# A change to a kernel

A Trainium2 kernel in raw Bass for eight cores. Each change is traced through the code before it is run; then its result is given, and at the end why.

## The inputs

From the reference program:

~~~python
kernel_name = 'mk_xattn_seq_d2_seqx_r4_d8e294'
~~~

The reference program's inputs, by name, type and shape, before any split over the cores:

~~~text
x: float32 [8, 256, 512]
ctx_2048: float32 [8, 256, 512]
L0_xattn_Wq: float32 [32, 256]
L0_xattn_bq: float32 [32]
L0_xattn_Wk: float32 [32, 256]
L0_xattn_bk: float32 [32]
L0_xattn_Wv: float32 [256, 256]
L0_xattn_bv: float32 [256]
L1_xattn_ln1_w: float32 [512]
L1_xattn_ln1_b: float32 [512]
L1_xattn_ln2_w: float32 [512]
L1_xattn_ln2_b: float32 [512]
L1_xattn_maa_x: float32 [512]
L1_xattn_maa_w1: float32 [512, 160]
L1_xattn_maa_w2: float32 [5, 32, 512]
L1_xattn_maa_stack: float32 [1, 5, 512]
L1_xattn_time_decay: float32 [512]
L1_xattn_td_w1: float32 [512, 64]
L1_xattn_td_w2: float32 [64, 512]
L1_xattn_u: float32 [32, 16, 1]
L1_xattn_Wr: float32 [512, 512]
L1_xattn_Wk: float32 [512, 512]
L1_xattn_Wv: float32 [512, 512]
L1_xattn_Wg: float32 [512, 512]
L1_xattn_Wo: float32 [512, 512]
L1_xattn_gn_w: float32 [512]
L1_xattn_gn_b: float32 [512]
L1_xattn_ffn_maa_k: float32 [512]
L1_xattn_ffn_maa_r: float32 [512]
L1_xattn_Wfk: float32 [512, 512]
L1_xattn_Wfr: float32 [512, 512]
L1_xattn_Wfv: float32 [512, 512]
~~~

## The kernel

This version passes the check below. Parts that the changes do not touch are left out, as marked.

~~~python
from contextlib import ExitStack
import concourse.bass as bass
from concourse import mybir
ALU = mybir.AluOpType
ACT = mybir.ActivationFunctionType
AX_X, AX_XY = mybir.AxisListType.X, mybir.AxisListType.XY
F32 = mybir.dt.float32
NCORES = 8
P = 128
TOK, E = 256, 512
NH = 2
T = TOK // NH
# ... lines 13 to 15 left out
SL = E // P
G = D // SL
DM, DD = 32, 64
NMIX = 5
MIX_K, MIX_W, MIX_V, MIX_R, MIX_G = range(NMIX)
# ... lines 21 to 34 left out
VECS = ["ln1_w", "ln1_b", "maa_x", "time_decay", "u", "gn_w", "gn_b", "ln2_w", "ln2_b", "ffn_k", "ffn_r"]
# ... lines 36 to 48 left out
AT = {use: i for i, use in enumerate(FRONT)}
FILLS = {"load": 12, "shift": 4, "h": 2}
_INS = ["wqk", "bqk", "ctx", "x", "wv", "consts", "heads", "state", "maa_w1", "maa_w2", "td_w1", "td_w2",
        "Wv", "Wk", "Wr", "Wg", "Wo", "Wfk", "Wfr", "Wfv"]
def xattn_rwkv_kernel(nc, io, out_dram):
    with ExitStack() as ctx:
        def sb(name, *shape):
            return ctx.enter_context(nc.sbuf_tensor(name, list(shape), F32))
        def sem(name):
            return ctx.enter_context(nc.semaphore(name))
# ... lines 59 to 72 left out
        w_proj = {n: sb(n, P, SL, SL, P) for n in ["Wr", "Wk", "Wv", "Wg", "Wfk"]}
# ... lines 74 to 76 left out
        vecs = {n: consts[:, VEC0 + i * SL:VEC0 + (i + 1) * SL] for i, n in enumerate(VECS)}
# ... lines 78 to 81 left out
        eps_col = sb("eps_col", P, 1)
        half_neg = sb("half_neg", P, 1)
# ... lines 84 to 92 left out
        x_res = sb("x_res", P, NH, E)
# ... lines 94 to 100 left out
        xx = xm[MIX_G]
# ... lines 102 to 114 left out
        ln2_stat, ln2_mv, ln2_var, ln2_rstd = sb("ln2_stat", P, NH, 6), sb("ln2_mv", P, NH, 2), sb("ln2_var", P, NH), sb("ln2_rstd", P, NH)
        ln2_neg_mean, ln2_shift = sb("ln2_neg_mean", P, 1), sb("ln2_shift", P, 1)
        xn2 = xn
        xc, sx2 = xa, sx
        xk2, xr2 = ctx_in[:, :, :].rearrange("p a (c t) -> p (a c) t", t=TOK), x_in[:, :, :].rearrange("p a (c t) -> p (a c) t", t=TOK)
# ... lines 120 to 126 stand in the diff
        decay_bank = (bank[5], bank[1])
        var_of, rstd_of = xcT_bank[:, 0:T], xcT_bank[:, T:2 * T]
        fr_bank, fv_bank = (bank[0], xcT_bank), (bank[5], bank[1])
        fk_bank = (bank[2], bank[7], bank[3], bank[4])
        shift_bank = wo_bank
# ... lines 132 to 147 left out
        w_landed = {n: sem(f"{n}_landed") for n in ["Wv", "Wk", "Wr", "Wg", "Wo", "Wfk", "Wfr", "Wfv"]}
# ... lines 149 to 154 left out
        scores_filled, max_ready, exp_ready, sum_inv_ready = sem("scores_filled"), sem("max_ready"), sem("exp_ready"), sem("sum_inv_ready")
        attn_ready, attnT_filled = sem("attn_ready"), sem("attnT_filled")
        attnT_ready = [sem(f"attnT{n}_ready") for n in range(NT)]
# ... lines 158 to 164 stand in the diff
        mixed = [sem(f"mixed{f}") for f in range(NMIX)]
        xm_ready = [sem(f"xm{f}_ready") for f in range(NMIX)]
        slot_filled, slot_mixed, xv_ready = sem("slot_filled"), sem("slot_mixed"), sem("xv_ready")
# ... lines 168 to 177 left out
        bonus_cross_ready, r_mod_ready = sem("bonus_cross_ready"), sem("r_mod_ready")
        sq_ready, var_filled, gstd_ready, grstd_ready = (sem(n) for n in ["sq_ready", "var_filled", "gstd_ready", "grstd_ready"])
        weighted, normed, gated, wo_filled, x1_ready = (sem(n) for n in ["weighted", "normed", "gated", "wo_filled", "x1_ready"])
# ... lines 181 to 187 stand in the diff
            "stat2_ready", "mv2_ready", "lvar2_ready", "lrstd2_ready", "xn2_ready"])
        fk1_filled = sem("fk1_filled")
        xcT_filled, xc_ready, sx2_ready, xk2_ready, xr2_ready = (sem(n) for n in ["xcT_filled", "xc_ready", "sx2_ready", "xk2_ready", "xr2_ready"])
# ... lines 191 to 197 left out
        def drained(h, use):
            if use == "k":
                return k_second_ready, KEYS_READY[h]
            if use == "v":
                return v_ready, SL + 1
            if h == 0 and use in ("v0", "v1", "v2", "v3"):
                return v_ready, int(use[1]) + 1
            if use == "m2":
                return (xm_ready[MIX_V], 1) if h > 0 else (slot_mixed, SL)
            if use == "td2" and h == 0:
                return rate_ready, 1
            if use == "td2s":
                return rate_ready, SL
            s, per = DRAINED[use]
            return s, (h + 1) * per
        def front_bank(h, use):
            return bank[FRONT_BANKS[h, use]]
        def filled(h, use):
            return AT[h, use] + 1
# ... lines 217 to 233 left out
        def _(sp):
# ... lines 235 to 253 left out
            load(w_proj["Wg"][:], io["Wg"], w_landed["Wg"])
# ... lines 255 to 262 left out
            for h in range(NH):
                for c, cols in enumerate(FV_COLS):
                    sp.wait_ge(out_ready, h * len(FV_COLS) + c + 1)
                    sp.dma_start(out_dram[toks(h), cols], x_res[:, h, cols]).then_inc(out_stored, 16)
# ... lines 267 to 270 left out
        def _(pe):
# ... lines 272 to 320 left out
            def claim(h, use):
                ps = FRONT_BANKS[h, use]
                before = [u for u in FRONT[:AT[h, use]] if FRONT_BANKS[u] == ps]
# ... lines 324 to 326 left out
            def front_xnT(h):
# ... lines 328 to 331 left out
                last.then_inc(front_filled, 1)
            def front_w1_first():
# ... lines 334 to 338 left out
                last.then_inc(front_filled, 1)
            def front_w1(h):
# ... lines 341 to 344 left out
                last.then_inc(front_filled, 1)
            def mix(h, *group):
                pe.wait_ge(ha_ready, h + 1)
                ps = [slots(claim(h, f"m{f}")) for f in group]
                for s in range(SL):
                    for f, of in zip(group, ps):
                        lo = f * DM % P
                        w2, hid = maa_w2a, h_a
                        early = (h, f) == (0, MIX_V) and s in VALUE_SLOT_BANK
                        into = bank[VALUE_SLOT_BANK[s]][:, 0:T] if early else of[:, s, :]
                        last = mm(into, w2[lo:lo + DM, s, :], hid[lo:lo + DM, toks(h)], start=True, stop=True)
                        if early:
                            last.then_inc(slot_filled, 1)
                        if s == SL - 1:
                            last.then_inc(front_filled, 1)
            def first_values():
                for s in range(SL):
                    pe.wait_ge(values_centred, s + 1)
                    pe.wait_ge(xv_ready, s + 1)
                    for o in range(SL):
                        ps = claim(0, f"v{o}") if s == 0 else front_bank(0, f"v{o}")
                        for slot, b in VALUE_SLOT_BANK.items():
                            if s == 0 and b == FRONT_BANKS[0, f"v{o}"]:
                                pe.wait_ge(slot_mixed, slot + 1)
# ... lines 369 to 375 stand in the diff
                x = xm[MIX_V] if (h, f) == (1, MIX_G) else xm[f]
# ... lines 377 to 384 stand in the diff
                for to in range(G):
                    last = mm(ps[H * to:H * (to + 1), :], ident[:, H * g:H * (g + 1)], v_sb[:, :, toks(0)], start=True, stop=True)
                last.then_inc(front_filled, 1)
            def td_hidden(h):
                pe.wait_ge(xm_ready[MIX_W], h + 1)
                ps = claim(h, "td1")
                mixing_input = xx if h == 0 else xx1
                for s in range(SL):
                    mm(ps[0:DD, 0:T], td_w1[:, s, :], xm[MIX_W][:, s, :], start=(s == 0), stop=(s == SL - 1))
                    last = mm(ps[DD:DD + DM, 0:T], maa_w1[:, s, P:NMIX * DM], mixing_input[:, s, :], start=(s == 0), stop=(s == SL - 1))
                last.then_inc(front_filled, 1)
            def first_decay():
                pe.wait_ge(tw_ready, 1)
                ps = slots(claim(0, "td2"))
                mm(ps[:, 0, :], td_w2[:, 0, :], tw[:, toks(0)], start=True, stop=True).then_inc(front_filled, 1)
            def decay_and_gate(h):
                pe.wait_ge(tw_ready, h + 1)
                use, slots_of = ("td2s", range(1, SL)) if h == 0 else ("td2", range(SL))
                ps, of_gate = slots(claim(h, use)), slots(claim(h, "m4"))
                for s in range(SL):
                    if s in slots_of:
                        decay = mm(ps[:, s, :], td_w2[:, s, :], tw[:, toks(h)], start=True, stop=True)
                        if s == SL - 1:
                            decay.then_inc(front_filled, 1)
                    last = mm(of_gate[:, s, :], maa_w2b[:, s, :], h_b[:, toks(h)], start=True, stop=True)
                last.then_inc(front_filled, 1)
            def wkv_bonus(h):
                pe.wait_ge(w_heads, 16)
                pe.wait_ge(v_ready, SL + 1)
                pe.wait_ge(bonus_cross_ready, h + 1)
                for s in range(SL):
                    last = mm(head_bank[:, 0:T + HT], head_sum, bonus[:, s, :], start=(s == 0), stop=(s == SL - 1))
                last.then_inc(bonus_filled, 1)
# ... lines 418 to 434 left out
            def head_variance(h):
                for s in range(SL):
                    pe.wait_ge(sq_ready, h * SL + s // PAIR * PAIR + PAIR)
                    last = mm(var_of, head_mean, sq[:, s, toks(h)], start=(s == 0), stop=(s == SL - 1))
                last.then_inc(var_filled, 1)
            def token_sum(ps, x, w, slots_of, first, last, cols=slice(0, E)):
                for s in slots_of:
                    done = mm(ps[:, cols], x[:, s], w[:, s, cols], start=(first and s == slots_of[0]), stop=(last and s == slots_of[-1]))
# ... lines 443 to 449 stand in the diff
            def back_bias(h, slots_of, cols=slice(0, E)):
                pe.wait_ge(w_landed["Wo"], 16)
                pe.wait_ge(gate_b_ready, SL)
                token_sum(wo_bank, gate_b[:, :, toks(h)], w_tok["Wo"], slots_of, False, False, cols)
            def back_wo(h):
                for s in range(SL):
                    pe.wait_ge(normed, SL + s + 1 if h > 0 else SL)
                    last = mm(wo_bank[:, :], yw[:, s, toks(h)], w_tok["Wo"][:, s, :], start=False, stop=(s == SL - 1))
                last.then_inc(wo_filled, 1)
            def back_xcT(h):
                pe.wait_ge(xn2_ready, h + 1)
                for s in range(SL):
                    last = nc.tensor.transpose(slots(xcT_bank)[:, s, :], xn2[:, h, s * P:(s + 1) * P], ident)
# ... lines 463 to 469 stand in the diff
            def back_fk(outs):
# ... lines 471 to 477 stand in the diff
                if outs[-1] == SL - 1:
                    last.then_inc(front_filled, 1)
            def back_fk_by_slot():
                for s in range(SL):
                    pe.wait_ge(xk2_ready, SL + s + 1)
                    for o in range(SL):
                        if s == 0 and o == 0:
                            pe.wait_ge(relu_ready, 1)
                        last = mm(fk_bank[o][:, 0:T], w_proj["Wfk"][:, s, o, :], xk2[:, s, toks(1)], start=(s == 0), stop=(s == SL - 1))
                        if s == SL - 1:
                            last.then_inc(fk1_filled, 1)
            def back_fr(h):
# ... lines 490 to 496 stand in the diff
                pe.wait_ge(w_landed["Wfv"], 16)
                pe.wait_ge(kk_ready, (h + 1) * SL)
# ... lines 499 to 522 left out
            mix(0, MIX_V, MIX_W, MIX_K, MIX_R)
# ... lines 524 to 527 left out
            project(0, "k0", "Wk", MIX_K, range(0, 1))
# ... lines 529 to 533 left out
            project(0, "k", "Wk", MIX_K, range(1, SL))
            front_w1(1)
            mix(1, MIX_V, MIX_K)
            project(0, "r", "Wr", MIX_R)
            project(1, "v", "Wv", MIX_V)
            mix(1, MIX_W, MIX_R)
            project(1, "k", "Wk", MIX_K)
            wkv_bonus(0)
# ... lines 542 to 544 left out
            wkv_bonus_out(0)
            project(0, "g", "Wg", MIX_G)
            wkv_reduce(0, 1)
# ... lines 548 to 559 stand in the diff
            back_shift(0)
# ... lines 561 to 569 stand in the diff
            back_fv(0, 0)
            back_xcT(1)
            back_fv(0, 1)
# ... lines 573 to 577 left out
        def _(dve):
            v = nc.vector
            def attention():
                dve.wait_ge(w_bqk, 16)
                dve.wait_ge(q_filled, 1)
                v.tensor_scalar(q_blocks, q_bank[:, 0:P], bqk[:, 0:1], None, ALU.add).then_inc(q_ready, 1)
# ... lines 584 to 602 left out
            def value_sums(s):
                if s == 0:
                    dve.wait_ge(w_landed["Wv"], 16)
                v.tensor_reduce(value_sum[:, s, :], w_proj["Wv"][:, s, :, :].rearrange("p o (g h) -> p h o g", h=H), AX_XY, ALU.add).then_inc(value_summed, 1)
            def first_state():
                dve.wait_ge(w_state, 16)
                of = state0.rearrange("p (s j) -> p s j", j=D)
                v.tensor_reduce(state_sum[:, :], of, AX_X, ALU.add).then_inc(state_summed, 1)
                dve.wait_ge(state_summed, 1)
                v.scalar_tensor_tensor(pairs[:, :, :, 0].rearrange("p (s c) r -> p s (c r)", s=SL), state_sum[:, :].unsqueeze(2).to_broadcast([P, SL, D]), -1.0 / D, of, ALU.mult, ALU.add)\
# ... lines 613 to 616 left out
            def invert(n):
                dve.wait_ge(exp_ready, n + 1)
                v.reciprocal(sum_inv[:, n:n + 1], row_sum[:, n:n + 1]).then_inc(sum_inv_ready, 1)
# ... lines 620 to 622 left out
            def attention_residual(h):
                dve.wait_ge(w_const, 16)
                dve.wait_ge(attn_filled, h + 1)
                v.scalar_tensor_tensor(x_res[:, h, :], out_bank[h][:, :], bv[:, h:h + 1], x_in[:, h, :], ALU.add, ALU.add).then_inc(x_mid_ready, 1)
            def normalise(dst, h, mean, inv_std, done):
                v.tensor_scalar(dst[:, h, :].rearrange("p (s g h) -> p h g s", s=SL, g=G), x_res[:, h, :].rearrange("p (h g s) -> p h g s", s=SL, g=G),
                                mean, inv_std, ALU.subtract, ALU.mult).then_inc(done, 1)
            def front_ln(h):
                dve.wait_ge(x_mid_ready, h + 1)
                v.bn_stats(ln_stat[:, h, :], x_res[:, h, :]).then_inc(stat_ready, 1)
# ... lines 633 to 637 left out
                v.tensor_scalar(ln_var[:, h:h + 1], ln_mv[:, h, 1:2], EPS, None, ALU.add).then_inc(lvar_ready, 1)
            def front_ln_apply(h):
                dve.wait_ge(first_std_ready, 1)
                v.reciprocal(ln_rstd[:, 0:1], ln_var[:, 0:1]).then_inc(lrstd_ready, 1)
                dve.wait_ge(lrstd_ready, h + 1)
                normalise(xn, h, ln_mv[:, h, 0:1], ln_rstd[:, h:h + 1], xn_ready)
            def front_tokens(h):
                dve.wait_ge(w_const, 16)
                dve.wait_ge(xa_prev_ready, 1)
                for s in range(SL):
                    now = xa[:, s, h * T + 1:(h + 1) * T + 1]
                    dve.wait_ge(xa_ready, s + 1)
                    v.tensor_tensor(sx[:, s, toks(h)], xa[:, s, h * T:(h + 1) * T], now, ALU.subtract).then_inc(sx_ready, 1)
                    dve.wait_ge(sx_ready, s + 1)
                    v.scalar_tensor_tensor(xx[:, s, :], sx[:, s, toks(h)], vecs["maa_x"][:, s:s + 1], now, ALU.mult, ALU.add).then_inc(xx_ready, 1)
            def mix(h, f):
                if h > 0:
                    dve.wait_ge(sx1_ready, SL)
                ps = slots(front_bank(h, f"m{f}"))
                dve.wait_ge(front_filled, filled(h, f"m{f}"))
                for s in range(SL):
                    v.scalar_tensor_tensor(ps[:, s, :], ps[:, s, :], maa_stack[:, f, s:s + 1], sx[:, s, toks(h)], ALU.add, ALU.mult).then_inc(mixed[f], 1)
                done = h + 1 if f != MIX_V else 1
                dve.wait_ge(mixed[f], done * SL)
                v.tensor_tensor(xm[f][:, :, :], ps, xa[:, :, h * T + 1:(h + 1) * T + 1], ALU.add).then_inc(xm_ready[f], 1)
            def mix_gate(h):
                if h > 0:
                    dve.wait_ge(sx1_ready, SL)
                    dve.wait_ge(front_filled, filled(1, "v"))
# ... lines 667 to 694 left out
            def first_key():
# ... lines 696 to 698 left out
                v.tensor_tensor(firsts(k_mod[:, some, toks(0)]), firsts(k_sb[:, some, toks(0)]), seconds(w_tok1[:, some, toks(0)]), ALU.mult).then_inc(k_first0_ready, 1)
            def decay_of_pairs(h):
                some = slice(1, SL) if h == 0 else slice(0, SL)
                dve.wait_ge(w_ready, 2 + h)
                v.tensor_tensor(pair_decay[:, h, some, 1:T1], firsts(w_tok1[:, some, toks(h)]), seconds(w_tok1[:, some, toks(h)]), ALU.mult).then_inc(pair_decay_ready, 1)
            def wkv_bonus(h):
                dve.wait_ge(k_ready, KEYS_READY[h])
                dve.wait_ge(front_filled, filled(h, "r"))
                if h > 0:
                    dve.wait_ge(bonus_filled, h)
                ps = slots(front_bank(h, "r"))
                dve.wait_ge(uk_ready, (h + 1) * SL)
                v.tensor_tensor(bonus[:, :, 0:T], ps, bonus[:, :, 0:T], ALU.mult).then_inc(bonus_ready, SL)
                v.tensor_tensor(bonus[:, :, T:T + HT], seconds(ps), firsts(k_sb[:, :, toks(h)]), ALU.mult).then_inc(bonus_cross_ready, 1)
            def wkv_receptance(h):
# ... lines 714 to 717 left out
                v.tensor_tensor(seconds(ps), seconds(ps), firsts(w_tok1[:, :, toks(h)]), ALU.mult).then_inc(r_mod_ready, 1)
            def wkv_bonus_v(h):
                dve.wait_ge(bonus_filled, h + 1)
                if h > 0:
                    dve.wait_ge(reduced, SL)
                dve.wait_ge(front_filled, filled(1, "td1"))
                c_row = head_bank[:, 0:T].unsqueeze(1).to_broadcast([P, SL, T])
                v.tensor_tensor(bonus_v[:, :, toks(h)], v_sb[:, :, toks(h)], c_row, ALU.mult).then_inc(bonus_v_ready, 1)
                c_row = head_bank[:, T:T + HT].unsqueeze(1).to_broadcast([P, SL, HT])
                v.tensor_tensor(bonus_v2[:, :, :], firsts(v_sb[:, :, toks(h)]), c_row, ALU.mult).then_inc(bonus_v_ready, 1)
            def first_products():
# ... lines 729 to 732 left out
                v.tensor_tensor(states[:, 0, 0:SL, :], vrep[:, 0, :, toks(0)], k_row, ALU.mult).then_inc(kv_ready, 1)
                dve.wait_ge(front_filled, filled(0, "spread1"))
                v.tensor_tensor(states[:, 0, SL:2 * SL, :], slots(front_bank(0, "spread1")), k_row, ALU.mult).then_inc(kv_ready, 1)
            def wkv_add(h, c):
                dve.wait_ge(kv_ready, GP)
                v.tensor_tensor(*add_operands(h, c), ALU.add).then_inc(added, 1)
            def wkv_scan(h, c):
                n = h * SL + c // (G // GP)
                dve.wait_ge(row0_ready, 1 + h * (c // 2 + 1))
                if h * NCH + c < DVE_KV:
                    dve.wait_ge(added, c + 1)
                else:
                    dve.wait_ge(pool_added, h * NCH + c + 1 - DVE_KV)
                if n == 0:
                    dve.wait_ge(first_decay_ready, 1)
                else:
                    dve.wait_ge(decay_ready, n)
                w = decay_rows(n).rearrange("p a t -> p (a t)")
                for lo in range(0, CROWS, SROWS):
                    st = pairs[:, c, lo:lo + SROWS, :].rearrange("p a t -> p (a t)")
                    v.tensor_tensor_scan(st, w, st, 0.0, ALU.mult, ALU.add).then_inc(scanned, 1)
            def wkv_prod(h, c, n=1):
                s = c // (G // GP)
                dve.wait_ge(r_mod_ready, h + 1)
                dve.wait_ge(scanned, GP * (h * NCH + c + n))
                r_row = slots(front_bank(h, "r"))[:, s, :].rearrange("p (m e) -> p m e", e=2).unsqueeze(1).to_broadcast([P, n * CROWS, HT, 2])
                freed = h * NCH + c + n - 1 - NS
                if freed >= 0:
                    dve.wait_ge(reduced, freed // (G // GP) + 1)
                st = pairs[:, c:c + n, :, 0:HT].rearrange("p b r m -> p (b r) m").unsqueeze(3).to_broadcast([P, n * CROWS, HT, 2])
                out = states[:, buf(h, c):buf(h, c) + n, :, :].rearrange("p b r (m e) -> p (b r) m e", e=2)
                v.tensor_tensor(out, st, r_row, ALU.mult).then_inc(prod_ready, n)
            def back_weight(h):
# ... lines 766 to 768 left out
                v.tensor_tensor(yw[:, :, toks(h)], slots(reduce_bank), gate_w[:, :, toks(h)], ALU.mult).then_inc(weighted, 1)
            def back_scale(h):
                dve.wait_ge(gstd_ready, h + 1)
                if h == 0:
                    v.reciprocal(rstd[:, toks(0)], rstd[:, toks(0)]).then_inc(grstd_ready, 1)
                    dve.wait_ge(grstd_ready, 1)
                    r_row = rstd[:, toks(0)].unsqueeze(1).to_broadcast([P, SL, T])
                    v.tensor_tensor(yw[:, :, toks(0)], slots(reduce_bank), r_row, ALU.mult).then_inc(scaled, 1)
                    return
                v.reciprocal(rstd_of, rstd[:, toks(h)]).then_inc(grstd_ready, 1)
                dve.wait_ge(grstd_ready, h + 1)
                dve.wait_ge(weighted, 1)
                dve.wait_ge(gate_b_ready, SL)
                for s in range(SL):
                    scale = v.tensor_tensor(yw[:, s, toks(h)], yw[:, s, toks(h)], rstd_of, ALU.mult)
                    if s == 0:
                        scale.then_inc(normed, 1)
                        continue
                    scale.then_inc(slot_scaled, 1)
                    dve.wait_ge(slot_scaled, s)
                    v.tensor_tensor(yw[:, s, toks(h)], yw[:, s, toks(h)], gate_b[:, s, toks(h)], ALU.add).then_inc(normed, 1)
            def back_gate():
                dve.wait_ge(gate_ready, 1)
                dve.wait_ge(affine_ready, SL)
                v.tensor_tensor(yw[:, :, toks(0)], slots(reduce_bank), gate[:, :, toks(0)], ALU.mult).then_inc(normed, SL)
            def back_ln(h):
                dve.wait_ge(wo_filled, h + 1)
# ... lines 796 to 803 stand in the diff
                normalise(xn2, h, ln2_mv[:, h, 0:1], ln2_rstd[:, h:h + 1], xn2_ready)
            def back_keys(h):
                for s in range(SL):
                    now, n = xc[:, s, h * T + 1:(h + 1) * T + 1], s + 1
                    dve.wait_ge(xc_ready, 1 + h * SL + n)
                    v.tensor_tensor(sx2[:, s, toks(h)], xc[:, s, h * T:(h + 1) * T], now, ALU.subtract).then_inc(sx2_ready, 1)
                    dve.wait_ge(sx2_ready, n)
                    v.scalar_tensor_tensor(xk2[:, s, toks(h)], sx2[:, s, toks(h)], vecs["ffn_k"][:, s:s + 1], now, ALU.mult, ALU.add).then_inc(xk2_ready, 1)
            def back_first_keys():
                dve.wait_ge(shift_filled, 1)
                dve.wait_ge(ffn_vecs_ready, 2)
                dve.wait_ge(xc_ready, 1 + SL)
                for s in range(SL):
                    v.scalar_tensor_tensor(xk2[:, s, 1:T], slots(shift_bank)[:, s, 1:T], ffn_vecs[:, 0, s:s + 1], xc[:, s, 2:T + 1], ALU.mult, ALU.add).then_inc(xk2_ready, 1)
            def back_receptance(h):
                now = xc[:, :, h * T + 1:(h + 1) * T + 1]
                dve.wait_ge(sx2_ready, SL)
                for s in range(SL):
                    v.scalar_tensor_tensor(xr2[:, s, toks(h)], sx2[:, s, toks(h)], vecs["ffn_r"][:, s:s + 1], now[:, s, :], ALU.mult, ALU.add).then_inc(xr2_ready, 1)
            def back_out(h):
                dve.wait_ge(th_ffn_ready, h + 1)
                for c, cols in enumerate(FV_COLS):
                    n = h * len(FV_COLS) + c + 1
                    dve.wait_ge(fv_filled, n)
                    v.scalar_tensor_tensor(th_ffn[:, h, cols], th_ffn[:, h, cols], 1.0, fv_bank[c][:, 0:cols.stop - cols.start], ALU.add, ALU.mult).then_inc(gated_ffn, 1)
                    dve.wait_ge(gated_ffn, n)
                    v.scalar_tensor_tensor(x_res[:, h, cols], th_ffn[:, h, cols], 0.5, x_res[:, h, cols], ALU.mult, ALU.add).then_inc(out_ready, 1)
            v.memset(ones[:, :], 1.0).then_inc(consts_set, 1)
            v.memset(eps_col[:, :], EPS).then_inc(consts_set, 1)
            v.memset(half_neg[:, :], -0.5).then_inc(consts_set, 1)
# ... lines 834 to 845 left out
            mix(0, MIX_W)
            mix(0, MIX_K)
            mix(0, MIX_R)
# ... lines 849 to 851 left out
            wkv_add(0, 0)
            wkv_scan(0, 0)
# ... lines 854 to 873 stand in the diff
            wkv_scan(0, 6)
            wkv_scan(0, 7)
            wkv_prod(0, 6, 2)
# ... lines 877 to 890 stand in the diff
            wkv_scan(1, 5)
            wkv_prod(1, 4, 2)
            wkv_scan(1, 6)
            wkv_prod(1, 6)
            wkv_scan(1, 7)
            wkv_prod(1, 7)
            back_weight(1)
            back_scale(1)
# ... lines 899 to 905 left out
        def _(act):
            a = nc.scalar.activation
            def attention_inputs():
                act.wait_ge(consts_set, CONSTS_SET)
                a(wait_col[:, :], half_neg[:, :], ACT.Exp)
                act.wait_ge(w_bqk, 16)
                act.wait_ge(k_filled, 1)
                a(k_rep, k_bank[:, :], ACT.Identity, bias=bqk[:, 1:2]).then_inc(k_ready_a, 1)
            def attention_exp(n):
                act.wait_ge(max_ready, n + 1)
                a(exp_n[:, n, :], score_bank[n][:, :], ACT.Exp, bias=neg_max[:, n:n + 1], accum_out=row_sum[:, n:n + 1]).then_inc(exp_ready, 1)
            def value_copy(c):
                act.wait_ge(v0_filled, 2 * c + 2)
                a(vT[:, 2 * c:2 * c + 2, :].rearrange("p m c -> p (m c)"), value_bank[c][:, :], ACT.Copy).then_inc(vT_ready, 1)
            def attn_copy(n):
                act.wait_ge(attnT_filled, n + 1)
                a(exp_T[:, n, :], attnT_bank[n][:, :], ACT.Copy).then_inc(attnT_ready[n], 1)
            def value_means(q):
                act.wait_ge(value_summed, PAIR * (q + 1))
                some = slice(PAIR * q, PAIR * (q + 1))
                a(value_mean[:, some, :], value_sum[:, some, :], ACT.Copy, scale=1.0 / D).then_inc(value_mean_ready, 1)
            def front_prev():
                act.wait_ge(w_state, 16)
                a(xa[:, :, 0], prev_att, ACT.Copy).then_inc(xa_prev_ready, 1)
            def first_std():
                act.wait_ge(mv_ready, 1)
                a(ln_var[:, 0:1], ln_mv[:, 0, 1:2], ACT.Sqrt, bias=eps_col[:, 0:1]).then_inc(first_std_ready, 1)
            def front_xa(h):
                act.wait_ge(front_filled, filled(h, "xnT"))
                ps = slots(front_bank(h, "xnT"))
                for s in range(SL):
                    a(xa[:, s, h * T + 1:(h + 1) * T + 1], ps[:, s, :], ACT.Identity, bias=vecs["ln1_b"][:, s:s + 1], scale=vecs["ln1_w"][:, s:s + 1]).then_inc(xa_ready, 1)
            def front_apply():
                act.wait_ge(mv_ready, NH)
                a(ln2_neg_mean[:, :], ln_mv[:, 1, 0:1], ACT.Copy, scale=-1.0).then_inc(neg_mean_ready, 1)
                act.wait_ge(neg_mean_ready, 1)
                act.wait_ge(lrstd_ready, NH)
                a(ln2_shift[:, :], ln2_neg_mean[:, :], ACT.Copy, scale=ln_rstd[:, 1:2]).then_inc(mean_scaled, 1)
                act.wait_ge(mean_scaled, 1)
                a(xn[:, 1, :].rearrange("p (s g h) -> p h g s", s=SL, g=G), x_res[:, 1, :].rearrange("p (h g s) -> p h g s", s=SL, g=G),
                  ACT.Identity, bias=ln2_shift[:, 0:1], scale=ln_rstd[:, 1:2]).then_inc(xn_ready, 1)
            def front_h(h):
                act.wait_ge(front_filled, filled(h, "w1"))
                ps = front_bank(h, "w1")
                a(h_a[:, toks(h)], ps[:, 0:T], ACT.Tanh).then_inc(ha_ready, 1)
            def td_hidden(h):
                act.wait_ge(front_filled, filled(h, "td1"))
                a(low_act[0:DD + DM, toks(h)], front_bank(h, "td1")[0:DD + DM, 0:T], ACT.Tanh).then_inc(tw_ready, 1)
            def td_rate(h, s):
                act.wait_ge(front_filled, filled(h, "td2s" if h == 0 and s > 0 else "td2"))
                if h > 0:
                    act.wait_ge(w_ready, 2)
                a(rate[:, s, :], slots(front_bank(h, "td2"))[:, s, :], ACT.Exp, bias=vecs["time_decay"][:, s:s + 1]).then_inc(rate_ready, 1)
            def td_token(h, some):
                act.wait_ge(rate_ready, h * SL + some.stop)
                a(w_tok1[:, some, toks(h)], rate[:, some, :], ACT.Exp, scale=-1.0).then_inc(w_ready, 1)
            def td_decay(h, s):
# ... lines 963 to 968 left out
                a(decay_rows(n), pair_decay[:, h, s, :].unsqueeze(1).to_broadcast([P, SROWS, T1]), ACT.Copy).then_inc(decay_ready, 1)
            def evacuate(h, use, dst, ready):
                act.wait_ge(front_filled, filled(h, use))
                a(dst[:, :, toks(h)], slots(front_bank(h, use)), ACT.Copy).then_inc(ready, 1)
            def spread(g):
                act.wait_ge(front_filled, filled(0, f"spread{g}"))
                if g == 1:
                    act.wait_ge(kv_ready, GP)
                a(vrep[:, g, :, toks(0)], slots(front_bank(0, f"spread{g}")), ACT.Copy).then_inc(spread_ready, 1)
            def first_values():
                for o in range(SL):
                    act.wait_ge(front_filled, filled(0, f"v{o}"))
                    a(v_sb[:, o, toks(0)], front_bank(0, f"v{o}")[:, 0:T], ACT.Copy).then_inc(v_ready, 1)
            def keys(h, use, some):
                act.wait_ge(front_filled, filled(h, use))
                ps = slots(front_bank(h, use))[:, some, :]
                a(k_sb[:, some, toks(h)], ps, ACT.Copy).then_inc(k_ready, 1)
                a(seconds(k_mod[:, some, toks(h)]), seconds(ps), ACT.Copy).then_inc(k_second_ready, 1)
            def front_gate(h):
                act.wait_ge(front_filled, filled(h, "g"))
                a(gate[:, :, toks(h)], slots(front_bank(h, "g")), ACT.Silu).then_inc(gate_ready, 1)
            def gate_affine(h):
                act.wait_ge(gate_ready, h + 1)
                act.wait_ge(front_filled, filled(1, "w1"))
                for s in range(SL):
                    a(gate_w[:, s, toks(h)], gate[:, s, toks(h)], ACT.Copy, scale=vecs["gn_w"][:, s:s + 1]).then_inc(gate_w_ready, 1)
                act.wait_ge(gate_w_ready, SL)
                for s in range(SL):
                    a(gate_b[:, s, toks(h)], gate[:, s, toks(h)], ACT.Copy, scale=vecs["gn_b"][:, s:s + 1]).then_inc(gate_b_ready, 1)
            def back_x1(h):
                act.wait_ge(stat2_ready, h + 1)
                a(x_res[:, h, :], wo_bank[:, :], ACT.Copy).then_inc(x1_ready, 1)
# ... lines 1001 to 1004 left out
            def bring_sqrt():
                a(wait_col[:, :], eps_col[:, :], ACT.Sqrt)
            def back_affine():
                act.wait_ge(scaled, 1)
                for s in range(SL):
                    a(slots(reduce_bank)[:, s, :], yw[:, s, toks(0)], ACT.Identity, bias=vecs["gn_b"][:, s:s + 1], scale=vecs["gn_w"][:, s:s + 1]).then_inc(affine_ready, 1)
            def back_gstd(h):
                act.wait_ge(var_filled, h + 1)
                a(rstd[:, toks(h)], var_of, ACT.Sqrt, bias=eps_col[:, 0:1]).then_inc(gstd_ready, 1)
            def bonus_keys(h, some):
                act.wait_ge(k_ready, KEYS_READY[h] if some.stop == SL else 1)
                if h > 0:
                    act.wait_ge(bonus_filled, h)
                for s in range(some.start, some.stop):
# ... lines 1019 to 1024 stand in the diff
                a(ln2_shift[:, :], ln2_neg_mean[:, :], ACT.Copy, scale=ln2_rstd[:, h:h + 1]).then_inc(mean2_scaled, 1)
# ... lines 1026 to 1031 stand in the diff
                    a(xr2[:, s, 1:T], slots(shift_bank)[:, s, 1:T], ACT.Copy, scale=ffn_vecs[:, 1, s:s + 1]).then_inc(xr2_scaled, 1)
            def back_xc(h):
                act.wait_ge(xcT_filled, h + 1)
                if h == 0:
                    a(xc[:, :, 0], prev_ffn, ACT.Copy).then_inc(xc_ready, 1)
                for s in range(SL):
                    a(xc[:, s, h * T + 1:(h + 1) * T + 1], slots(xcT_bank)[:, s, :], ACT.Identity, bias=vecs["ln2_b"][:, s:s + 1], scale=vecs["ln2_w"][:, s:s + 1])\
                        .then_inc(xc_ready, 1)
            def back_kk(h):
                if h == 0:
                    act.wait_ge(front_filled, filled(h, "fk"))
# ... lines 1043 to 1051 left out
            def back_th(h):
                act.wait_ge(fr_filled, h + 1)
                act.wait_ge(weighted, 1)
                a(th_ffn[:, h, :], fr_bank[h][:, :], ACT.Tanh, scale=0.5).then_inc(th_ffn_ready, 1)
# ... lines 1056 to 1066 left out
            bring_sqrt()
# ... lines 1068 to 1100 left out
            bring_sqrt()
            back_square(0)
            back_gstd(0)
# ... lines 1104 to 1117 stand in the diff
            back_x1(1)
            back_xc(1)
            back_kk(1)
            back_th(1)
# ... lines 1122 to 1130 stand in the diff
            def centre_values(s):
                pool.wait_ge(value_mean_ready, s // PAIR + 1)
                of = w_proj["Wv"][:, s, :, :].rearrange("p o (g h) -> p (o g) h", h=H)
                g_.tensor_tensor(of, of, value_mean[:, s, :].unsqueeze(1).to_broadcast([P, SL * G, H]), ALU.subtract).then_inc(values_centred, 1)
            def row0(c):
                pool.wait_ge(prod_ready, c + 2)
                g_.tensor_copy(pairs[:, c:c + 2, :, 0], pairs[:, c:c + 2, :, HT]).then_inc(row0_ready, 1)
            def keys(h):
# ... lines 1139 to 1141 left out
                g_.tensor_tensor(firsts(k_mod[:, some, toks(h)]), firsts(k_sb[:, some, toks(h)]), seconds(w_tok1[:, some, toks(h)]), ALU.mult).then_inc(k_first_ready, 1)
            def products(h, c):
# ... lines 1144 to 1157 left out
                g_.tensor_tensor(*kv_operands(h, c), ALU.mult).then_inc(pool_kv_ready, 1)
            def add(h, c):
                pool.wait_ge(pool_kv_ready, h * NCH + c + 1 - DVE_KV)
                if h > 0:
                    pool.wait_ge(row0_ready, 1 + c // 2 + 1)
                g_.tensor_tensor(*add_operands(h, c), ALU.add).then_inc(pool_added, 1)
# ... lines 1164 to 1178 stand in the diff
            def front_shift():
                for s in range(SL):
                    pool.wait_ge(xa_ready, SL + s + 1)
                    g_.tensor_tensor(sx[:, s, toks(1)], xa[:, s, T:2 * T], xa[:, s, T + 1:2 * T + 1], ALU.subtract).then_inc(sx1_ready, 1)
            pool.wait_ge(consts_set, CONSTS_SET)
            for n in range(NT):
                pool.wait_ge(sum_inv_ready, n + 1)
                g_.tensor_scalar(exp_n[:, n, :], exp_n[:, n, :], sum_inv[:, n:n + 1], 1.0, ALU.mult, ALU.mult).then_inc(attn_ready, 1)
# ... lines 1187 to 1192 left out
            g_.tensor_tensor(shift_diff[:, 1:T], ident[:, 0:T - 1], ident[:, 1:T], ALU.subtract).then_inc(shift_diff_ready, 1)
# ... lines 1194 to 1198 left out
            add(0, 1)
            for c in range(3, NCH):
                products(0, c)
                add(0, c - 1)
            keys(1)
            products(1, 0)
            add(0, NCH - 1)
            row0(0)
            for c in range(1, 6):
                products(1, c)
                add(1, c - 1)
# ... lines 1210 to 1223 stand in the diff
    from concourse import mybir as _mybir
    from concourse.bass_utils import run_bass_kernel_spmd as run
# ... lines 1226 to 1238 left out
    column = {n: channels(t(pre1 + {"ffn_k": "ffn_maa_k", "ffn_r": "ffn_maa_r"}.get(n, n)).reshape(E), 0) for n in VECS}
    stack = channels(t(pre1 + "maa_stack").reshape(NMIX, E), 1).transpose(1, 0, 2).reshape(P, NMIX * SL)
    arrays = {
# ... lines 1242 to 1247 left out
        "maa_w2": channels(np.concatenate([t(pre1 + "maa_w2").reshape(NMIX * DM, E), t(pre1 + "maa_stack").reshape(NMIX, E)[MIX_G:]], axis=0), 1).transpose(0, 2, 1),
# ... lines 1249 to 1253 left out
    for n in ["Wr", "Wk", "Wv", "Wg", "Wfk"]:
# ... lines 1255 to 1258 left out
    for core in range(NCORES):
# ... lines 1260 to 1269 left out
~~~

## The check

Each version is built for the chip and then run in the instruction-level simulator with its race detector on. The run must end, and the outputs must be finite and agree with the reference within bounds. A version can fail by a data race, a semaphore race, a deadlock, NaN or inf, wrong values, a read of memory that it has not written, or a refusal by the build. The simulator fills memory that was never written with NaN and refuses most reads of bytes that still belong to an earlier tile.

## Change 1, to the kernel above

~~~diff
--- before.py
+++ after.py
@@ -120,7 +120,7 @@
         shift_diff = sb("shift_diff", P, T)
         value_sum, value_mean = shift_diff[:, 0:SL * H].rearrange("p (s h) -> p s h", h=H), wv[:, 1, 0:SL * H].rearrange("p (s h) -> p s h", h=H)
         state_sum = sb("state_sum", P, SL)
-        ffn_vecs, ffn_first = sb("ffn_vecs", P, 2, SL), sb("ffn_first", P, 3, SL)
+        ffn_vecs, ffn_first = sb("ffn_vecs", P, 2, SL), sb("ffn_first", P, SL)
         kk = [inv_diag[:, :, :], exp_sum[:, :].rearrange("p (s t) -> p s t", t=T)]
         bank = [ctx.enter_context(nc.psum_tensor(f"bank{i}", [P, 512], F32)) for i in range(8)]
         reduce_bank, head_bank, wo_bank, xcT_bank, fill_bank = bank[3], bank[4], bank[7], bank[6], bank[7]
@@ -158,7 +158,7 @@
         attn_filled, x_mid_ready = sem("attn_filled"), sem("x_mid_ready")
         front_filled = sem("front_filled")
         stat_ready, mv_ready, lvar_ready, lrstd_ready, xn_ready = (sem(n) for n in ["stat_ready", "mv_ready", "lvar_ready", "lrstd_ready", "xn_ready"])
-        first_std_ready, neg_mean_ready, mean_scaled = sem("first_std_ready"), sem("neg_mean_ready"), sem("mean_scaled")
+        first_std_ready, neg_mean_ready, mean_scaled, first_std2_ready = (sem(n) for n in ["first_std_ready", "neg_mean_ready", "mean_scaled", "first_std2_ready"])
         xa_prev_ready = sem("xa_prev_ready")
         xa_ready, sx_ready, sx1_ready, xx1_ready = (sem(n) for n in ["xa_ready", "sx_ready", "sx1_ready", "xx1_ready"])
         xx_ready, ha_ready = sem("xx_ready"), sem("ha_ready")
@@ -181,7 +181,7 @@
         gate_b_ready, slot_scaled, affine_ready = sem("gate_b_ready"), sem("slot_scaled"), sem("affine_ready")
         value_summed, value_mean_ready, values_centred, state_summed = sem("value_summed"), sem("value_mean_ready"), sem("values_centred"), sem("state_summed")
         xr2_scaled = sem("xr2_scaled")
-        scaled, ffn_vecs_ready, first_scaled, first_added = sem("scaled"), sem("ffn_vecs_ready"), sem("first_scaled"), sem("first_added")
+        scaled, ffn_vecs_ready, first_added = sem("scaled"), sem("ffn_vecs_ready"), sem("first_added")
         shift_diff_ready, shift_filled, sx2_first_ready = sem("shift_diff_ready"), sem("shift_filled"), sem("sx2_first_ready")
         neg_mean2_ready, mean2_scaled = sem("neg_mean2_ready"), sem("mean2_scaled")
         stat2_ready, mv2_ready, lvar2_ready, lrstd2_ready, xn2_ready = (sem(n) for n in [
@@ -369,7 +369,7 @@
                         last = mm(ps[:, 0:T], w_proj["Wv"][:, s, o, :], xm[MIX_V][:, s, :], start=(s == 0), stop=(s == SL - 1))
                         if s == SL - 1:
                             last.then_inc(front_filled, 1)
-            def project(h, use, name, f, outs=range(SL), last_part=True):
+            def project(h, use, name, f, outs=range(SL)):
                 pe.wait_ge(w_landed[name], 16)
                 pe.wait_ge(xm_ready[f], h + 1 if f != MIX_V else 1)
                 ps = slots(claim(h, use))
@@ -377,8 +377,7 @@
                 for o in outs:
                     for s in range(SL):
                         last = mm(ps[:, o, :], w_proj[name][:, s, o, :], x[:, s, :], start=(s == 0), stop=(s == SL - 1))
-                if last_part:
-                    last.then_inc(front_filled, 1)
+                last.then_inc(front_filled, 1)
             def spread(g):
                 pe.wait_ge(v_ready, SL)
                 ps = claim(0, f"spread{g}")
@@ -443,7 +442,8 @@
                 return done
             def back_residual(h):
                 if h > 0:
-                    pe.wait_ge(xr2_ready, h * SL)
+                    pe.wait_ge(xk2_ready, SL)
+                    pe.wait_ge(xr2_scaled, SL)
                 pe.wait_ge(gate_ready, 1)
                 pe.wait_ge(x_mid_ready, h + 1)
                 mm(wo_bank[:, :], ident, x_res[:, h, :], start=True, stop=False)
@@ -463,7 +463,7 @@
                 last.then_inc(xcT_filled, 1)
             def back_shift(h):
                 pe.wait_ge(shift_diff_ready, 1)
-                pe.wait_ge(xn2_ready, h + 1)
+                pe.wait_ge(x1_ready, h + 1)
                 for s in range(SL):
                     last = mm(slots(shift_bank)[:, s, 1:T], xn2[:, h, s * P:(s + 1) * P], shift_diff[:, 1:T], start=True, stop=True)
                 last.then_inc(shift_filled, 1)
@@ -471,7 +471,7 @@
                 pe.wait_ge(w_landed["Wfk"], 16)
                 ps = slots(claim(0, "fk"))
                 pe.wait_ge(xk2_ready, SL)
-                pe.wait_ge(first_added, 1)
+                pe.wait_ge(first_added, SL)
                 for o in outs:
                     for s in range(SL):
                         last = mm(ps[:, o, :], w_proj["Wfk"][:, s, o, :], xk2[:, s, toks(0)], start=(s == 0), stop=(s == SL - 1))
@@ -490,7 +490,7 @@
                 pe.wait_ge(w_landed["Wfr"], 16)
                 if h == 0:
                     pe.wait_ge(relu_ready, 1)
-                    pe.wait_ge(first_added, 2)
+                    pe.wait_ge(first_added, 2 * SL)
                 pe.wait_ge(xr2_ready, (h + 1) * SL)
                 token_sum(fr_bank[h], xr2[:, :, toks(h)], w_tok["Wfr"], range(SL), True, True).then_inc(fr_filled, 1)
             def back_fv(h, c, slots_of=range(SL)):
@@ -548,12 +548,11 @@
             project(1, "r", "Wr", MIX_R)
             wkv_reduce(0, 2)
             wkv_reduce(0, 3)
+            wkv_bonus(1)
+            head_variance(0)
             back_residual(0)
-            project(1, "g", "Wg", MIX_G, range(0, 1), last_part=False)
-            head_variance(0)
-            project(1, "g", "Wg", MIX_G, range(1, SL))
+            project(1, "g", "Wg", MIX_G)
             back_wo(0)
-            wkv_bonus(1)
             wkv_reduce(1, 0)
             wkv_bonus_out(1)
             back_xcT(0)
@@ -561,9 +560,9 @@
             wkv_reduce(1, 1)
             back_fk(range(0, SL))
             wkv_reduce(1, 2)
+            back_residual(1)
             back_fr(0)
             wkv_reduce(1, 3)
-            back_residual(1)
             head_variance(1)
             back_bias(1, range(0, 1))
             back_wo(1)
@@ -796,8 +795,13 @@
                 v.bn_stats(ln2_stat[:, h, :], wo_bank[:, :]).then_inc(stat2_ready, 1)
                 dve.wait_ge(stat2_ready, h + 1)
                 v.bn_aggr(ln2_mv[:, h, :], ln2_stat[:, h, :]).then_inc(mv2_ready, 1)
+                if h == 0:
+                    return
                 dve.wait_ge(mv2_ready, h + 1)
                 v.tensor_scalar(ln2_var[:, h:h + 1], ln2_mv[:, h, 1:2], EPS, None, ALU.add).then_inc(lvar2_ready, 1)
+            def back_first_rstd():
+                dve.wait_ge(first_std2_ready, 1)
+                v.reciprocal(ln2_rstd[:, 0:1], ln2_var[:, 0:1]).then_inc(lrstd2_ready, 1)
             def back_ln_apply(h):
                 dve.wait_ge(lrstd2_ready, h + 1)
                 dve.wait_ge(x1_ready, h + 1)
@@ -854,20 +858,20 @@
             second_input()
             mix_gate(0)
             decay_of_pairs(0)
-            wkv_scan(0, 1)
             mix(1, MIX_V)
             mix(1, MIX_K)
+            wkv_scan(0, 1)
             wkv_bonus(0)
             wkv_receptance(0)
+            wkv_prod(0, 0, 2)
+            mix(1, MIX_W)
             wkv_scan(0, 2)
+            mix(1, MIX_R)
             wkv_scan(0, 3)
-            mix(1, MIX_W)
-            wkv_prod(0, 0, 2)
-            mix(1, MIX_R)
             wkv_bonus_v(0)
             wkv_prod(0, 2, 2)
+            wkv_scan(0, 4)
             mix_gate(1)
-            wkv_scan(0, 4)
             wkv_scan(0, 5)
             wkv_prod(0, 4, 2)
             decay_of_pairs(1)
@@ -877,14 +881,15 @@
             wkv_bonus(1)
             wkv_receptance(1)
             wkv_scan(1, 0)
+            wkv_bonus_v(1)
+            back_scale(0)
             wkv_scan(1, 1)
-            back_scale(0)
+            back_gate()
             wkv_prod(1, 0, 2)
-            back_gate()
             wkv_scan(1, 2)
             back_ln(0)
+            back_first_rstd()
             wkv_scan(1, 3)
-            wkv_bonus_v(1)
             wkv_prod(1, 2, 2)
             wkv_scan(1, 4)
             back_first_keys()
@@ -1019,6 +1024,7 @@
                     a(bonus[:, s, 0:T], k_sb[:, s, toks(h)], ACT.Copy, scale=vecs["u"][:, s:s + 1]).then_inc(uk_ready, 1)
             def back_apply(h):
                 act.wait_ge(mv2_ready, h + 1)
+                a(ln2_var[:, 0:1], ln2_mv[:, h, 1:2], ACT.Sqrt, bias=eps_col[:, 0:1]).then_inc(first_std2_ready, 1)
                 a(ln2_neg_mean[:, :], ln2_mv[:, h, 0:1], ACT.Copy, scale=-1.0).then_inc(neg_mean2_ready, 1)
                 act.wait_ge(neg_mean2_ready, 1)
                 act.wait_ge(lrstd2_ready, h + 1)
@@ -1026,6 +1032,15 @@
                 act.wait_ge(mean2_scaled, 1)
                 a(xn2[:, h, :].rearrange("p (s g h) -> p h g s", s=SL, g=G), wo_bank[:, :].rearrange("p (h g s) -> p h g s", s=SL, g=G),
                   ACT.Identity, bias=ln2_shift[:, 0:1], scale=ln2_rstd[:, h:h + 1]).then_inc(xn2_ready, 1)
+                a(x_res[:, h, :], wo_bank[:, :], ACT.Copy).then_inc(x1_ready, 1)
+            def back_first_token(x, name):
+                if name == "ffn_k":
+                    act.wait_ge(xc_ready, 1 + SL)
+                    for s in range(SL):
+                        a(ffn_first[:, s:s + 1], xc[:, s, 1:2], ACT.Identity, bias=xc[:, s, 0:1], scale=-1.0).then_inc(sx2_first_ready, 1)
+                    act.wait_ge(sx2_first_ready, SL)
+                for s in range(SL):
+                    a(x[:, s, 0:1], ffn_first[:, s:s + 1], ACT.Identity, bias=xc[:, s, 1:2], scale=vecs[name][:, s:s + 1]).then_inc(first_added, 1)
             def back_scale_shift():
                 act.wait_ge(xk2_ready, SL)
                 for s in range(SL):
@@ -1104,14 +1119,15 @@
             back_affine()
             td_decay(1, 2)
             front_gate(1)
-            gate_affine(1)
-            back_x1(0)
+            bring_sqrt()
             back_apply(0)
             td_decay(1, 3)
             back_xc(0)
+            back_first_token(xk2, "ffn_k")
             back_scale_shift()
+            back_first_token(xr2, "ffn_r")
+            gate_affine(1)
             back_kk(0)
-            bring_sqrt()
             back_square(1)
             back_gstd(1)
             back_th(0)
@@ -1122,9 +1138,9 @@
         @block.gpsimd
         def _(pool):
             g_ = nc.gpsimd
-            def ln_power(h, var, rstd_col, lvar_s, lrstd_s):
-                pool.wait_ge(lvar_s, h + 1)
-                g_.tensor_tensor(rstd_col[:, h:h + 1], var[:, h:h + 1], half_neg[:, 0:1], ALU.pow).then_inc(lrstd_s, 1)
+            def second_power():
+                pool.wait_ge(lvar2_ready, 1)
+                g_.tensor_tensor(ln2_rstd[:, 1:2], ln2_var[:, 1:2], half_neg[:, 0:1], ALU.pow).then_inc(lrstd2_ready, 1)
             def first_power():
                 pool.wait_ge(lvar_ready, 1)
                 g_.tensor_tensor(ln_rstd[:, 1:2], ln_var[:, 1:2], half_neg[:, 0:1], ALU.pow).then_inc(lrstd_ready, 1)
@@ -1164,15 +1180,6 @@
             def ffn_scales():
                 for i, n in enumerate(["ffn_k", "ffn_r"]):
                     g_.tensor_tensor(ffn_vecs[:, i, :], vecs[n], vecs["ln2_w"], ALU.mult).then_inc(ffn_vecs_ready, 1)
-            def first_token():
-                pool.wait_ge(xc_ready, 1 + SL)
-                g_.tensor_tensor(ffn_first[:, 0, :], xc[:, :, 0], xc[:, :, 1], ALU.subtract).then_inc(sx2_first_ready, 1)
-                pool.wait_ge(sx2_first_ready, 1)
-                for i, n in enumerate(["ffn_k", "ffn_r"]):
-                    g_.tensor_tensor(ffn_first[:, 1 + i, :], ffn_first[:, 0, :], vecs[n], ALU.mult).then_inc(first_scaled, 1)
-                pool.wait_ge(first_scaled, 2)
-                for i, x in enumerate([xk2, xr2]):
-                    g_.tensor_tensor(x[:, :, 0], ffn_first[:, 1 + i, :], xc[:, :, 1], ALU.add).then_inc(first_added, 1)
             def receptance_add():
                 pool.wait_ge(xr2_scaled, SL)
                 g_.tensor_tensor(xr2[:, :, 1:T], xr2[:, :, 1:T], xc[:, :, 2:T + 1], ALU.add).then_inc(xr2_ready, SL)
@@ -1210,14 +1217,12 @@
                 if c % 2 == 1:
                     row0(c + 1)
             add(1, 5)
-            ln_power(0, ln2_var, ln2_rstd, lvar2_ready, lrstd2_ready)
             products(1, 6)
             products(1, 7)
             add(1, 6)
-            first_token()
             add(1, 7)
             receptance_add()
-            ln_power(1, ln2_var, ln2_rstd, lvar2_ready, lrstd2_ready)
+            second_power()
 def kernel(**inputs):
     import numpy as np
     import concourse.bacc as bacc
~~~

### Trace

1. Hunks in order.
 - `ffn_first` shrinks from [P,3,SL] to [P,SL].
 - `first_std2_ready` is added and `first_scaled` removed.
 - `project` loses `last_part`.
 - `back_residual(1)` waits on `xk2_ready` and `xr2_scaled` instead of `xr2_ready`.
 - `back_shift` waits on `x1_ready` instead of `xn2_ready`.
 - `first_added` counts become SL and 2*SL.
 - PE order: `wkv_bonus(1)` and `head_variance(0)` move up, `project(1,"g")` becomes whole, and `back_residual(1)` precedes `back_fr(0)`.
 - DVE: `back_ln(0)` stops after the aggregate, `back_first_rstd` is new, and scans, mixes and `wkv_bonus_v(1)` are reordered.
 - ACT: `back_apply` gains a Sqrt and the x_res copy, `back_first_token` is new, and `gate_affine(1)` and `bring_sqrt` move.
 - Pool: `ln_power` becomes `second_power`, and `first_token` goes.

2. `project`. The split call gave one `front_filled` increment, on its second part; the whole call gives one too. `head_variance`, `back_residual` and `wkv_bonus` do not touch `front_filled`, so the order of its increments, and with it `AT`, is unchanged.

3. First-half rstd. DVE does `bn_aggr ... mv2_ready`, returns, then waits `first_std2_ready` 1. ACT in `back_apply(0)` waits `mv2_ready` 1, writes `ln2_var[:,0:1]` = Sqrt(var + eps) and increments. DVE then writes the reciprocal into `ln2_rstd[:,0:1]` and raises `lrstd2_ready` to 1, for which ACT waits later. The Sqrt precedes that wait, so there is no cycle in this pair. The value is 1/sqrt(var+eps), as before.

4. Can Pool's increment of `lrstd2_ready` meet ACT's wait for 1? `second_power` waits `lvar2_ready` 1, now incremented only in `back_ln(1)`, which waits `wo_filled` 2. PE's `back_wo(1)` stands behind `back_residual(1)`, whose `pe.wait_ge(xr2_scaled, SL)` is met by ACT instructions after `back_apply(0)`. So Pool's increment follows ACT's wait, and DVE's increment came before it. `back_ln_apply(1)` waits for 2 and gets exactly 2. Column 1 of `ln2_var` is written by DVE and column 0 by ACT, so they are disjoint.

5. Bank 7 after `back_wo(0)`. Readers are DVE `bn_stats` and then ACT, twice: xn2 and the x_res copy. ACT starts after `mv2_ready`, itself after `stat2_ready`, so the two engines do not read the bank together. `back_shift(0)` overwrites bank 7 after `x1_ready` 1, now incremented by the last ACT reader, on a strict FIFO queue. Is xn2 ordered for PE? `back_xcT(0)` just before it on PE waits `xn2_ready` 1. Keeping the old wait would have been the hazard; the new one fits the moved copy.

6. `back_residual(1)` writes bank 7 with `start=True`. The readers of `shift_bank` are `back_first_keys` (4 increments of `xk2_ready`) and `back_scale_shift` (4 of `xr2_scaled`). Both are waited for at 4. No third reader is printed. `x_res[:,1,:]` is guarded by `x_mid_ready` 2.

7. First token on ACT. After `xc_ready` 5 (column 0 plus four slots), trip s=0 gives `ffn_first[:,0:1]` = -1*xc[1] + xc[0], the sx difference; s=3 is alike. The wait is `sx2_first_ready` 4. Then x[:,s,0:1] = diff*vec + xc[1], which is right. Each bias, and the scale of the second call, is a [P,1] column, legal in SBUF. `first_added` reaches 4 after xk2 and 8 after xr2, in ACT order. `back_fk` waits 4 and `back_fr` waits 8. The xr2 call reuses `ffn_first`, already waited for. Columns 1:T belong to DVE, ACT and Pool writes that leave column 0 alone. `back_xc(1)` starts at column T+1.

8. Removed Pool `first_token`: its own waits leave with it, and `first_scaled` has no printed user left. `receptance_add` still waits `xr2_scaled` 4 and adds 4 to `xr2_ready`.

9. PE `wkv_bonus(1)` earlier. It writes bank 4 after `bonus_cross_ready` 2. DVE increments that after `wkv_bonus_v(0)` read bank 4 in program order. Does it block something DVE `wkv_bonus(1)` needs? That needs r(1), filled by `project(1,"r")` earlier on PE, and `uk_ready` 8 from ACT. No `bonus_keys(1)` stands in the printed ACT stretch from `back_square(0)` on, so the call is in the left-out lines before it. Could g(1) lie in bank 4 and clash? The old order wrote bank 4 after g(1) with no wait for the gate read, so g(1) would have been destroyed; the new order does not need that pairing.

10. `head_variance(0)` before g(1) and residual(0): `sq_ready` 4 requires all reductions of half 0, hence DVE's mixes and ACT's earlier evacuations. Bank 6 is then free of those readers. `project(1,"g")` needs `xm_ready[4]` 2 from `mix_gate(1)`, which runs before `scan(0,5)`.

11. DVE `wkv_bonus_v(1)` after `scan(1,0)`. It waits `bonus_filled` 2, `reduced` SL and td1(1). PE reaches `wkv_bonus(1)` after `wkv_reduce(0,3)` without needing `back_scale(0)`. PE `wkv_bonus_out(0)` consumed `bonus_v2` before the `reduced` count. What `bonus_v` aliases is left out.

12. Deadlock walk over the back. DVE stops at `back_first_rstd`. ACT must pass `td_decay(1,2)` and `front_gate(1)` first. g(1) is filled without DVE's later work. `td_decay(1,2)` has left-out waits; with two decay buffers it needs scans (1,0) and (1,1), both already issued. `td_decay(1,3)` would need scan (1,3), which follows the reciprocal and no later ACT work. Then `back_xc(0)` needs `back_xcT(0)`, behind `wkv_reduce(1,0)` (prod(1,0,2), issued) and `wkv_bonus_out(1)` (bonus_v(1), issued). `back_first_keys` feeds `back_scale_shift`, which feeds `back_residual(1)`. `gate_affine(1)` comes before `back_th(0)`, whose `weighted` 1 needs `gate_w`, so that is sound too.

13. Front DVE order: `scan(0,1)` now follows mix(1,V) and mix(1,K), and `scan(0,2)` follows mix(1,W). A cycle needs an ACT `td_decay` waiting on those scans ahead of `front_h(1)` or an evacuation that PE claims; that ACT order is left out. Printed waits of `mix` give no dependence on a scan. `prod(0,0,2)` waits `scanned` GP*2, met by scans 0 and 1. `wkv_bonus_v(0)` waits for td1(1), which needs mix(1,W), now earlier.

14. `back_bias` and `back_scale(1)` wait `gate_b_ready` 4, so the later `gate_affine(1)` is covered. `bring_sqrt` only moves, and function sets are loaded where needed.

15. Weighing: nothing printed fails. The riskiest new access is `back_shift(0)` overwriting bank 7 beside the moved x_res copy, closed by `pe.wait_ge(x1_ready, h + 1)`. What remains is the left-out ACT order against the moved scans (a hang) and hidden aliases of `bonus_v`. The forecast is a pass.

Verdict before the run: it passes the check (chance of passing: 84 in 100).

### Result

The version passed the check. It also gave the right result on a Trainium2 chip.

## Why change 1 passed

A near version failed with a data race:

~~~text
PsumBankConflict: PSUM bank conflict (core 0): PE WRITE(bank7) and the earlier Activation READ(bank7) both use PSUM bank 7, partitions 0-31, and nothing orders them: the earlier instruction is Activation instruction #93 and engine PE is only synchronized with Activation instructions through #92.
Prior Instruction I-1327 : ACT Activation out=[dt.float32@x_res_set:[[1024, 128], [1, 512]]] in=[dt.float32@bank7_set:[[512, 128], [1, 512]], 0, 1, 0] func=ActivationFunctionType.Copy  update:S[x1_ready]++1
[cut]
~~~

From that version to this one:

~~~diff
--- before.py
+++ after.py
@@ -464,5 +464,5 @@
             def back_shift(h):
                 pe.wait_ge(shift_diff_ready, 1)
-                pe.wait_ge(xn2_ready, h + 1)
+                pe.wait_ge(x1_ready, h + 1)
                 for s in range(SL):
                     last = mm(slots(shift_bank)[:, s, 1:T], xn2[:, h, s * P:(s + 1) * P], shift_diff[:, 1:T], start=True, stop=True)
@@ -1120,5 +1120,4 @@
             td_decay(1, 2)
             front_gate(1)
-            gate_affine(1)
             bring_sqrt()
             back_apply(0)
@@ -1128,4 +1127,5 @@
             back_scale_shift()
             back_first_token(xr2, "ffn_r")
+            gate_affine(1)
             back_kk(0)
             back_square(1)
~~~

The change moves half 0's `a(x_res[:, h, :], wo_bank[:, :], ACT.Copy)` from before `back_apply(0)` to its end, so bank 7 gains a later reader. PE's `back_shift(0)` then writes that bank through `shift_bank = wo_bank`. The line that orders them is `pe.wait_ge(x1_ready, h + 1)`. The copy carries `.then_inc(x1_ready, 1)`, and the ScalarE queue is strict FIFO, so the count also covers the xn2 read before it. PE's earlier `xn2_ready` wait in `back_xcT(0)` covers the xn2 data.

The near version waited there on `xn2_ready`, incremented one instruction too early. Its message fits that pair, though the entry for the PE write is cut: the prior reader I-1327, Activation #93, has x_res as output, bank 7 as input and `update:S[x1_ready]++1`, while PE is synchronized only through #92, which the printed order makes the xn2 write. The rule is in the message and in the PSUM page: two engines on one bank and quadrant need an order. The page says the chip does not arbitrate such a collision but raises an error; the near version's behaviour on a chip was not run.

The other lines that differ only move `gate_affine(1)` later on ACT; they touch neither access. The next overwrite, `back_residual(1)`, is held by `xk2_ready` and `xr2_scaled` at `SL`.

The trace in hindsight. The forecast was right. Step 5 decided it: it named the copy as bank 7's last reader, `x1_ready` as its count, and the old wait as the hazard, which is the near version's failure. Steps 9, 10, 12 and 13 rest partly on left-out lines: the placement of `bonus_keys(1)`, g(1)'s bank, the readers of bank 6, the two decay buffers and the front ACT order. Step 11 left the aliases of `bonus_v` open. The pass settles these for the simulator, with no race or deadlock, and the chip run gave the right values.

To carry over. When a read of a PSUM bank is moved behind another read on the same engine, check that the next writer on a different engine is ordered after the last reader, not only after the one before it.
